# A change to a kernel

A Trainium2 kernel in raw Bass. Each change is traced through the code before it is run; then its result is given, and at the end why.

## The inputs

The reference program's inputs, by name, type and shape:

~~~text
x: float32 [12500, 32]
src: int32 [412500]
dst: int32 [412500]
edge_type_86: int32 [412500]
L0_gnn_attn_w: float32 [64]
L1_gnn_weight: float32 [16, 32, 32]
L1_gnn_w_comp: float32 [86, 16]
L1_gnn_self_loop_weight: float32 [32, 32]
L1_gnn_A1_w: float32 [32, 32]
L1_gnn_A1_b: float32 [32]
L1_gnn_A2_w: float32 [32, 32]
L1_gnn_A2_b: float32 [32]
L1_gnn_rel_emb: float32 [86, 32]
~~~

## The kernel

This version passes the check below. Parts that the changes do not touch are left out, as marked.

~~~python
from contextlib import ExitStack
import concourse.bass as bass
from concourse import mybir
fp32 = mybir.dt.float32
bf16 = mybir.dt.bfloat16
fp16 = mybir.dt.float16
u32 = mybir.dt.uint32
ALU = mybir.AluOpType
ACT = mybir.ActivationFunctionType
AX = mybir.AxisListType
P = 128
N, D, E = 12500, 32, 412500
RELS, BASES = 86, 16
J = 98
NP = P * J
K = 62
GROUPS = 52
T = K * GROUPS
EP = P * T
EB = 512
NEB = EP // EB
SB = 14
SH = SB // 2
K1 = 24
# ... lines 25 to 30 stand in the diff
W0 = D + 2
R8 = 16
RP = -(-RELS // R8)
SLOTS = RP * R8
X1 = R8
M1 = X1 + 2 * D
W1 = M1 + R8 * D
STORED = (RP - 1) * W1 + M1 + (RELS - (RP - 1) * R8) * D
CN = 3 * D + SLOTS
CHUNKS = 7
TB = 3
JQ = J // CHUNKS
WC = RELS * D + CN
# ... lines 44 to 57 left out
assert 2 * (GROUPS - NB + 1) == J and PB == R8 and GROUPS1 % 2 == 0 and 0 < KT < K1
assert J == LOWS * (HIGHS - 1) + TALL and COLS0 % BATCH == 0 and 2 * BATCH <= PC - AHEAD0 + 1 and HIGHS <= R8
assert E <= EP and T * (P - 1) < E and N <= NP and EP % EB == 0 and J % SB == 0
class Order:
    def __init__(self, engine, sem):
        self.engine, self.sem, self.count = engine, sem, 0
    def done(self, ins):
        ins.then_inc(self.sem, 1)
        self.count += 1
        self.engine.wait_ge(self.sem, self.count)
def build(nc, x, src, dst, etype, attn_w, weight, w_comp, self_w, a1_w, a1_b, a2_w, a2_b, rel_emb, out):
    def dram(name, shape, dt=fp32):
        return nc.dram_tensor(name, shape, dt, kind="Internal").ap()
    src_d = dram("src_padded", (EP, 1), u32)
    row_d = dram("row_of_edge", (EP, 1), u32)
    rel_d = dram("relation_in_row", (EP, 1), u32)
    dst_d = dram("dst_float", (EP, 1))
    last_d = dram("last_dst_of_block", (NEB,))
    end_d = dram("end_of_partition", (1 + P,))
    feat0_d = dram("layer0_rows", (NP, F0))
    sdst_d = dram("dst_scores", (NP, 1))
    z0_d = dram("dst_score_at_starts", (EP, 1))
# ... lines 80 to 85 stand in the diff
        def sb(name, shape, dt=fp32):
            return ctx.enter_context(nc.sbuf_tensor(name, shape, dt))
        def sem(name):
            return ctx.enter_context(nc.semaphore(name))
# ... lines 90 to 92 left out
        agg = sb("aggregate_nodes", [P, J, W0])
        yhat = agg[:, :, :].rearrange("p j c -> p (j c)")[:, 0:J * D].rearrange("p (j c) -> p j c", c=D)
        shared = sb("weights_and_zeros", [P, WC + 3 * WC // 2 + K * D // 2])
        wall = shared[0:D + 1, 0:WC]
# ... lines 97 to 102 left out
        basis = shared[0:BASES, WC + WC // 2:WC + WC // 2 + D * D]
        comp_t = sb("w_comp_t", [BASES, RELS])
        rel_t = sb("rel_emb_t", [D, RELS])
        a1b = sb("a1_and_bias", [D, D + 1])
        wattn = sb("attention_weights", [P, 2 * D])
        ident = sb("identity", [P, P])
        nid_u = sb("node_id_u", [P, J], u32)
        nid = sb("node_id", [P, J])
        kcnt = sb("block_of_node", [P, J])
        kblk = sb("block_index", [P, J], u32)
# ... lines 113 to 118 left out
        scat = sb("start_index", [P, J], u32)
        last = sb("last_edge_index", [P, J], u32)
        idx = sb("edge_row_index", [P, NB, K], u32)
        one = sb("chunk_scalars", [P, 16])
        first_u = sb("first_dst_index", [P, 1], u32)
        cedge_u = sb("first_segment_end_index", [P, 1], u32)
        cbase_u = sb("chunk_base_u", [P, 1], u32)
        prev, cnt, full, thr, cbase, cedge, y0init, mnew, mcar, e1, e2, cneg = (one[:, i:i + 1] for i in range(12))
        ylast = sb("last_y_hat", [P, D])
        code_u = sb("code_u", [P, PC], u32)
        high_u = sb("high_u", [P, PC], u32)
        code = sb("code", [P, 2, PC], fp16)
        identh = sb("identity_h", [P, P], fp16)
        lowid_u = sb("low_id_u", [P, LOWS], u32)
# ... lines 133 to 138 stand in the diff
        cfix = sb("carry_fixed", [P, 2 * D])
        cnb = sb("carry_back", [P, 2, D + 1])
        LOW = 25800
        AW = LOW + T
        arena = sb("arena", [P, AW])
        sdst_e = arena[:, LOW:AW]
        def view(at, shape, dt=None):
# ... lines 146 to 159 left out
        def take(shape, dt=None):
            v = view(place_at[0], shape, dt)
            n = 1
            for size in shape:
                n *= size
            place_at[0] += n
            return v
        srci, eti, dsti, dstf = (view(i * T, [T], dt) for i, dt in enumerate((u32, u32, u32, None)))
# ... lines 168 to 171 left out
        par = view(4 * T + NEB, [T], u32)
        sq0 = sdst_e[:, 0:J * D].rearrange("p (j c) -> p j c", c=D)
        rowi = eti
# ... lines 175 to 178 left out
        feat0 = agg[:, :, :].rearrange("p j c -> p (j c)")[:, 0:J * F0].rearrange("p (j c) -> p j c", c=F0)
        r0 = take([K, W0])
        r0t = take([D + 1, K + 1])
        x0x = take([D + 1, K + 1])
        e0 = take([K])
        el0 = take([K])
        neg0 = take([K])
        tm0 = take([K])
        d0 = take([2 * K])
        m0 = take([2, K + 1])
        ct = take([3 * P])
        cy = take([P])
        cn = take([P])
        cd = take([2 * P])
        cf = take([P])
        onehot = [take([LOWS, BATCH * P // 2], bf16) for _ in range(2)]
        tparts = [take([LOWS, TW // 2], bf16) for _ in range(2)]
# ... lines 196 to 201 left out
        high0 = [spare0[:, i * PC * HIGHS:(i + 1) * PC * HIGHS].rearrange("p (k a) -> p k a", a=HIGHS) for i in range(2)]
        tab = agg[:, :, :].rearrange("p j c -> p (j c)")[:, 0:J * F0].rearrange("p (j c) -> p j c", c=F0)
        tb = view(0, [TB, RP, W1])
# ... lines 205 to 210 stand in the diff
        g1 = take([2, K1, W1])
        z1, r1, r1t, contx, r1t_tail, contx_tail = (
            shared[:, at:at + n].rearrange("p (a b) -> p a b", b=b) for at, n, b in (
                (0, K1 * D, D), (K1 * D, 2 * K1 * D, 2 * D), (3 * K1 * D, D * (K1 + 1), K1 + 1),
                (4 * K1 * D + D, D * (K1 + 1), K1 + 1), (5 * K1 * D + 2 * D, D * (KT + 1), KT + 1),
                (5 * K1 * D + KT * D + 3 * D, D * (KT + 1), KT + 1)))
        lg = take([K1])
        av = take([K1])
        spare = h[:, :, :].rearrange("p j c -> p (j c)")
        pr = spare[:, 0:K1 * (D + R8)].rearrange("p (k c) -> p k c", c=D + R8)
# ... lines 221 to 226 stand in the diff
        by_column = ps[:, 0:7, :].rearrange("p b c -> p (b c)")
        hrow = by_column[:, 0:T].bitcast(u32)
        z0p = by_column[:, 0:T]
# ... lines 230 to 232 left out
        codes = ps[:, 4, 0:BATCH * P // 2].bitcast(fp16)
        neg0p, slope0 = (ps[:, 5, i * K:(i + 1) * K] for i in range(2))
        sum0 = ps[:, 5, 2 * K:3 * K + 1]
        x0b = sum0[:, 1:]
        found = [ps[:, 6 + i, 0:HIGHS * FP] for i in range(2)]
        zp = ps[:, 0:2, :].rearrange("p b c -> p (b c)")[:, 0:D * (K1 + 1)].rearrange("p (c k) -> p c k", k=K1 + 1)
        msp = zp
        zp_tail = ps[:, 0:2, :].rearrange("p b c -> p (b c)")[:, 0:D * (KT + 1)].rearrange(
            "p (c k) -> p c k", k=KT + 1)
        relp = [ps[:, 4 + i, 0:K1] for i in range(2)]
        which = ps[:, 6, 0:K1 * R8].rearrange("p (k a) -> p k a", a=R8)
# ... lines 244 to 249 stand in the diff
        s_w = sem("s_w")
        s_pool_init = sem("s_pool_init")
        s_set = sem("s_set")
# ... lines 253 to 315 left out
        s_agg0 = [sem(f"s_agg0_{i}") for i in range(-(-(J - TB - 1) // (2 * TB)) + 1)]
        s_h1 = sem("s_h1")
# ... lines 318 to 323 left out
        s_pbank = sem("s_pbank")
        s_ev_act = sem("s_ev_act")
        s_ev_dve = sem("s_ev_dve")
# ... lines 327 to 332 stand in the diff
        s_g1 = [sem(f"s_g1_{i}") for i in range(2)]
        s_g1_free = sem("s_g1_free")
        s_z1 = sem("s_z1")
# ... lines 336 to 346 left out
        s_agg1 = [sem(f"s_agg1_{i}") for i in range(J // JQ)]
        s_out = sem("s_out")
        s_out_d = sem("s_out_d")
        STEP = 2 * TB
        ready = [0] + list(range(TB + 1, J - 1, STEP)) + [J]
        PARTS = len(ready) - 1
# ... lines 353 to 359 stand in the diff
        whole = P - 1
        cuts = [(0, 112), (112, 124), (124, 127)]
        e_rest, n_rest = E - whole * T, N - whole * J
# ... lines 363 to 370 left out
        def spread(ap, shape):
            return ap.unsqueeze(len(ap.shape)).to_broadcast(shape)
        block = ctx.enter_context(nc.Block())
        @block.sync
        def _(sp):
# ... lines 376 to 383 left out
            def load_edges(tile, ap, landed):
                ap = ap.bitcast(u32)
# ... lines 386 to 389 left out
            load_edges(srci, src, s_src_in)
# ... lines 391 to 393 left out
            load_edges(eti, etype, s_in)
            sp.wait_ge(s_src_in, 4 * 16)
            src_c = src_d.rearrange("(p t) c -> p (t c)", t=T)
            sp.dma_start(src_c, srci).then_inc(s_src_d, 16)
# ... lines 398 to 413 left out
            sp.dma_start(basis.rearrange("b (i o) -> b i o", o=D), weight).then_inc(s_w, 16)
# ... lines 415 to 420 left out
            sp.dma_start(wall[0:D, RELS * D + D:RELS * D + 2 * D], self_w).then_inc(s_w, 16)
            for i, (w, bias) in enumerate(((a1_w, a1_b), (a2_w, a2_b))):
# ... lines 423 to 425 left out
                sp.dma_start(wall[D:D + 1, at:at + D], bias.rearrange("(a b) -> a b", a=1)).then_inc(s_w, 16)
# ... lines 427 to 432 left out
            sp.dma_start(rel_d.rearrange("(p t) c -> p (t c)", t=T), par).then_inc(s_index_d, 16)
# ... lines 434 to 445 left out
            for i, part in enumerate((high, middle, low)):
                sp.dma_start(wbias[i:i + 1, :], part[D:D + 1, RELS * D:WC]).then_inc(s_wplaced, 16)
# ... lines 448 to 454 left out
            def store0(b, g, turn):
# ... lines 456 to 461 left out
                sp.dma_start(z1_h[:, bass.ds(g * 2, 2), :], zeros[:, :].unsqueeze(1).to_broadcast([P, 2, K * D // 2])) \
                    .then_inc(s_zero1_d, 16)
            t_j = table_d.rearrange("(p j r) c -> p j (r c)", j=J, r=RP)
            def clear_unused(g):
                sp.dma_start(t_j[:, bass.ds(g * 2, 2), STORED:RP * W1],
                             zeros[:, 0:RP * W1 - STORED].unsqueeze(1).to_broadcast([P, 2, RP * W1 - STORED])) \
                    .then_inc(s_zero1_d, 16)
            for it in range(0, QUADS - 1):
                for b in range(NB):
                    store0(b, NB * it + b, it + 1)
                    clear_unused(NB * it + b)
            for b in range(NB):
                store0(b, GROUPS - NB + b, QUADS)
                if b == 0:
                    clear_unused(GROUPS - NB)
# ... lines 477 to 483 stand in the diff
                             tb[:, b, :, :].rearrange("p r c -> p (r c)")[:, 0:STORED]).then_inc(s_tb[b], 16)
            store_table(0, 0)
            for it in range(0, (J - 1) // TB):
                for u in range(TB):
                    store_table((u + 1) % TB, TB * it + u + 1)
                    sp.wait_ge(s_tb[u], 16 * (it + 1))
                    sp.sem_inc(s_tb_free, 1)
            store_table((J - 1) % TB, J - 1)
            sp.dma_start(yhat_d.rearrange("(p j) c -> p j c", j=J), yhat).then_inc(s_yhat_d, 16)
# ... lines 493 to 499 stand in the diff
            def load1(at, k=K1):
                sp.dma_start(z1[:, 0:k, :], z1_c[:, bass.ds(at, k), :]).then_inc(s_z1, 16)
            def load_rel(b, at, k=K1):
# ... lines 503 to 508 left out
            load1(0)
            for b in range(2):
                load_rel(b, b * K1)
            for it in range(0, PAIRS1 - 1):
# ... lines 513 to 526 stand in the diff
            sp.wait_ge(s_zp, GROUPS1)
            load1(GROUPS1 * K1, KT)
            store1(1, GROUPS1 - 1, PAIRS1)
            store1(0, GROUPS1, PAIRS1 + 1, KT)
            stores = 0
            for q in range(J // JQ):
                sp.wait_ge(s_out, q + 1)
                at = slice(q * JQ, (q + 1) * JQ)
# ... lines 535 to 537 left out
                n = min(n_rest - q * JQ, JQ)
                if n > 0:
                    at = slice(q * JQ, q * JQ + n)
                    sp.dma_start(out[whole * J:N, :].rearrange("(p j) c -> p j c", p=1)[:, at, :],
                                 xt[whole:P, at, :]).then_inc(s_out_d, 16)
                    stores += 1
            sp.wait_ge(s_out_d, stores * 16)
            sp.wait_ge(s_zero1_d, ZEROED)
            sp.wait_ge(s_feat0_d, 16)
# ... lines 547 to 552 stand in the diff
                pool.indirect_dma_start(tile, None, table, bass.IndirectOffsetOnAxis(ap=index, axis=0)) \
                    .then_inc(done, 16)
            pool.iota(nid_u[:, :], [[1, J]], base=0, channel_multiplier=J).then_inc(s_pool_init, 1)
            pool.iota(cbase_u[:, :], [[0, 1]], base=0, channel_multiplier=T).then_inc(s_pool_init, 1)
            pool.iota(rel_u[:, :], [[1, R8]], base=0, channel_multiplier=0).then_inc(s_pool_init, 1)
            pool.iota(lowid_u[:, :], [[P, LOWS]], base=0, channel_multiplier=1).then_inc(s_pool_init, 1)
            pool.memset(ident[:, :], 0.0).then_inc(s_pool_init, 1)
            pool.wait_ge(s_pool_init, 5)
            pool.affine_select(out=ident[:, :], in_=ident[:, :], compare_op=ALU.not_equal, fill=1.0,
                               base=0, pattern=[[-1, P]], channel_multiplier=1).then_inc(s_pool_init, 1)
            pool.wait_ge(s_feat0_d, 16)
            def first0(b, lo=0, hi=K):
                pool.wait_ge(s_idx_first, 1)
                for k in range(lo, hi):
                    gather(g0[b][:, k, :], feat0_d, idx[:, b, k:k + 1], s_g0[b])
# ... lines 568 to 575 left out
            for j in range(J):
                if j % SH == 0 and j >= SB:
                    pool.wait_ge(s_blk_used, j // SH - 1)
                gather(blocks[:, j % SB, :], dst_b, kblk[:, j:j + 1], s_blk[j // SH % 2])
# ... lines 580 to 589 left out
            gather(y0init, sdst_d, first_u[:, 0:1], s_y0init)
# ... lines 591 to 593 left out
            for it in range(1, QUADS):
                for b in range(NB):
                    pool.wait_ge(s_idx0[b], 16 * it)
                    pool.wait_ge(s_g0_free, NB * it + b - 1)
                    pool.nop(nofuse=True)
                    for k in range(KP):
                        gather(g0[b][:, k, :], feat0_d, idx[:, b, k:k + 1], s_g0[b])
            def fix(rows, width, all_stored, groups, turn):
                pool.wait_ge(all_stored, groups + 1)
                gather(crow[:, 0:width], rows, cedge_u[:, 0:1], s_crow)
# ... lines 604 to 608 left out
            for j in range(AHEAD):
                gather(agg[:, j, :], r0_d, last[:, j:j + 1], s_agg0[part_of[j]])
            pool.wait_ge(s_zero1_d, ZEROED)
            for j in range(J):
                for i in range(j + AHEAD, min(j + AHEAD + 1, J)):
                    gather(agg[:, i, :], r0_d, last[:, i:i + 1], s_agg0[part_of[i]])
                pool.wait_ge(s_ev_act, 6 * j + 12)
# ... lines 616 to 626 stand in the diff
                    gather(ylast[:, :], yhat_d, first_u[:, 0:1], s_yinit)
            for it in range(1, PAIRS1):
                for b in range(2):
# ... lines 630 to 636 stand in the diff
            for k in range(KT):
                gather(g1[:, 0, k, :], table_d, idx[:, 0, k:k + 1], s_g1[0])
            fix(r1_d, 2 * D, s_r1_free, GROUPS1 + 1, 2)
            for j in range(J):
                gather(sums1[:, j, :], r1_d, last[:, j:j + 1], s_agg1[j // JQ])
        @block.scalar
        def _(act):
# ... lines 644 to 650 left out
            act.activation(dstf, dsti, ACT.Copy).then_inc(s_dstf, 1)
            act.wait_ge(s_pool_init, 6)
            act.activation(identb[:, :], ident[:, :], ACT.Copy).then_inc(s_identb, 1)
            act.wait_ge(s_wps, 1)
            per = 5
            for q in range(0, D, per):
                n = min(per, D - q)
                act.activation(wall[0:D, 0:RELS * D].rearrange("i (r o) -> i o r", o=D)[:, q:q + n, :],
                               ps[0:D, q // per, 0:n * RELS].rearrange("i (o r) -> i o r", r=RELS),
                               ACT.Copy).then_inc(s_wrel, 1)
            act.activation(wall[:, RELS * D + 3 * D:RELS * D + 3 * D + RELS], ps[0:D + 1, 6, 2 * RELS:3 * RELS], ACT.Copy).then_inc(s_wrel, 1)
            act.wait_ge(s_wrel, 8)
            act.wait_ge(s_w, 160)
            act.activation(rest, wall[:, :], ACT.Copy).then_inc(s_wrel, 1)
            act.wait_ge(s_wparts, 1)
            act.wait_ge(s_z0, 16)
            act.activation(z0p, z0, ACT.Copy).then_inc(s_z0p, 1)
            def soft0(g, u):
# ... lines 669 to 671 left out
                act.activation(x0x[:, :, 1:K + 1], d0[:, 0:K].unsqueeze(1).to_broadcast([P, D + 1, K]), ACT.Exp) \
                    .then_inc(s_x0, 1)
                act.wait_ge(s_r0_free, g + 1)
                act.activation(r0[:, :, D + 1], m0[:, b, 1:K + 1], ACT.Copy)
                act.wait_ge(s_scan0, g + 1)
                act.activation(r0[:, :, 0:D + 1], by_edge(r0t), ACT.Copy).then_inc(s_r0, 1)
            for it in range(0, QUADS - 1):
                for u in range(NB):
                    soft0(NB * it + u, u)
# ... lines 681 to 685 left out
            act.activation(one[:, 9:11], one[:, 9:11], ACT.Exp).then_inc(s_cex, 1)
            def root(c):
                at = slice(ready[c], ready[c + 1])
                act.wait_ge(s_sqrt_in, 1 + c)
                act.activation(rstd[:, at], small[:, at], ACT.Sqrt).then_inc(s_sqrt, 1)
            root(0)
            act.sem_inc(s_ev_act, 6)
            def take_transposed(b):
                act.activation(hT[:, b, :], ps[:, 7, 0:2 * P], ACT.Copy).then_inc(s_hT, 1)
            act.wait_ge(s_tp, 1)
            take_transposed(0)
            def slot(n, b):
                act.wait_ge(s_tp, n + 2)
                act.wait_ge(s_pnode, n + 1)
                take_transposed((b + 1) % TB)
                act.wait_ge(s_tb_free, n + 1)
                for q in (0, 2, 4):
                    act.wait_ge(s_pbank, 6 * n + q + 1)
                    act.activation(tb[:, b, q, M1:W1], ps[:, q, :], ACT.Copy).then_inc(s_ev_act, 1)
                act.wait_ge(s_pnode, n + 2)
                act.activation(tb[:, b, :, X1:M1], ps[:, 6, 0:2 * D].unsqueeze(1).to_broadcast([P, RP, 2 * D]),
                               ACT.Copy).then_inc(s_ev_act, 1)
                act.activation(tb[:, b, :, 0:X1], ps[:, 6, 3 * D:CN].rearrange("p (r a) -> p r a", a=R8),
                               ACT.Copy).then_inc(s_ev_act, 1)
# ... lines 710 to 719 stand in the diff
                        slot(cols[c] + TB * it + u, u)
                for u in range(count % TB):
                    slot(cols[c] + count // TB * TB + u, u)
            def relation(b, turn, k=K1):
                act.wait_ge(s_rel[b], 16 * turn)
                act.activation(relp[b][:, 0:k], rel[:, b, 0:k], ACT.Copy)
            def y_starts(g, k=K1, same=contx, y=zp):
                act.activation(same[:, :, 1:], cont[:, bass.ds(g * K1, k)].unsqueeze(1).to_broadcast([P, D, k]),
                               ACT.Copy)
# ... lines 729 to 748 stand in the diff
            edges1(GROUPS1 - 2, 0, PAIRS1)
            edges1(GROUPS1 - 1, 1, PAIRS1 + 1, k_next=KT, same=contx_tail, y=zp_tail)
            edges1(GROUPS1, 0, None, KT, r1t_tail)
        @block.tensor
        def _(pe):
# ... lines 754 to 756 left out
            for q in range(D):
                nc.tensor.matmul(ps[0:D, q // 5, q % 5 * RELS:(q % 5 + 1) * RELS], bas[:, :, q], comp_t[:, :],
                                 start=True, stop=True)
            nc.tensor.matmul(ps[0:D + 1, 6, 2 * RELS:3 * RELS], a1b[:, :], rel_t[:, :], start=True, stop=True) \
                .then_inc(s_wps, 1)
            pe.wait_ge(s_pool_init, 6)
            def spell(n):
                pe.wait_ge(s_code, (n * BATCH + BATCH - 1) // PC + 1)
                for c in range(BATCH):
                    g, i = divmod(n * BATCH + c, PC)
                    ins = nc.tensor.transpose(codes[:, c * P:(c + 1) * P],
                                              code[:, g % 2, i:i + 1].to_broadcast([P, P]), identh[:, :])
# ... lines 769 to 797 left out
            pe.wait_ge(s_h1, 1)
            pe.wait_ge(s_identb, 1)
            pe.wait_ge(s_wplaced, 9 * 16)
            def transpose_slot(n):
                parts = hsp[:, bass.ds(n, 1), :].rearrange("p a c -> p (a c)")
                for i in range(2):
                    ins = nc.tensor.matmul(ps[:, 7, i * P:(i + 1) * P], parts[:, i * P:(i + 1) * P], identb[:, :],
# ... lines 805 to 808 left out
            def slot(n, b):
# ... lines 810 to 812 left out
                for q in range(6):
# ... lines 814 to 817 left out
                    wide = min(PB, RELS - q * PB) * D
                    at = slice(q * 512, q * 512 + wide)
                    nc.tensor.matmul(ps[:, q, 0:wide], hT[:, b, 0:P], wa[:, at], start=True, stop=False)
                    nc.tensor.matmul(ps[:, q, 0:wide], hT[:, b, P:2 * P], wb[:, at], start=False, stop=True) \
                        .then_inc(s_pbank, 1)
                pe.wait_ge(s_ev_act, 6 * n + 6)
                at = slice(RELS * D, WC)
                nc.tensor.matmul(ps[:, 6, 0:CN], hT[:, b, 0:P], wa[:, at], start=True, stop=False)
                nc.tensor.matmul(ps[:, 6, 0:CN], hT[:, b, P:2 * P], wb[:, at], start=False, stop=False)
                nc.tensor.matmul(ps[:, 6, 0:CN], ones3[:, :], wbias[:, :], start=False, stop=True) \
                    .then_inc(s_pnode, 1)
            for c in range(PARTS):
                pe.wait_ge(s_h1, c + 1)
                count = cols[c + 1] - cols[c]
                for it in range(0, count // TB):
                    for u in range(TB):
# ... lines 834 to 839 stand in the diff
            ins.then_inc(s_ct, 1)
            pe.wait_ge(s_cback, 2)
            nc.tensor.transpose(ps[:, 1, 0:D], cn1[0:D, :], ident[0:D, 0:D]).then_inc(s_cb, 1)
        @block.vector
        def _(v):
# ... lines 845 to 848 left out
            v.memset(srci[:, pad:T], 0)
            v.memset(eti[:, pad:T], 0)
            v.memset(prev, -1.0)
            v.memset(dsti[:, pad:T], NP - 1).then_inc(s_set, 1)
            v.memset(zeros[:, :], 0.0)
            v.memset(ones3[:, :], 1.0)
            v.memset(wall[:, RELS * D + 3 * D + RELS:WC], 0.0)
            v.memset(wall[D:D + 1, RELS * D + D:RELS * D + 2 * D], 0.0)
            v.memset(wall[D:D + 1, 0:RELS * D], 0.0).then_inc(s_set, 1)
# ... lines 858 to 860 left out
            v.tensor_copy(lowid[:, :], lowid_u[:, :])
            done(v.tensor_copy(cbase, cbase_u[:, :]))
            roots = [0]
            def layer_norm(at, count, xc, sq, to):
                sm, wide = small[:, at], [P, count, D]
                done(v.tensor_reduce(sm, xt[:, at, :], AX.X, ALU.add))
                done(v.tensor_scalar(sm, sm, -1.0 / D, None, ALU.mult))
                done(v.tensor_tensor(xc, xt[:, at, :], spread(sm, wide), ALU.add))
                done(v.tensor_tensor(sq, xc, xc, ALU.mult))
                done(v.tensor_reduce(sm, sq, AX.X, ALU.add))
                v.tensor_scalar(sm, sm, 1.0 / D, EPS, ALU.mult, ALU.add).then_inc(s_sqrt_in, 1)
# ... lines 872 to 874 left out
                return v.scalar_tensor_tensor(out=to, in0=xc, scalar=0.0, in1=spread(sm, wide), op0=ALU.max,
                                              op1=ALU.mult)
            v.wait_ge(s_x, 5 * 16)
            h0 = feat0[:, :, H0:H0 + D]
            for at in halves:
                done(v.tensor_reduce(small[:, at], xt[:, at, :], AX.X, ALU.add))
                done(v.tensor_scalar(small[:, at], small[:, at], -1.0 / D, None, ALU.mult))
                v.tensor_tensor(h0[:, at, :], xt[:, at, :], spread(small[:, at], [P, J // 2, D]), ALU.add) \
                    .then_inc(s_centered, 1)
            for i, at in enumerate(halves):
                v.wait_ge(s_sq, i + 1)
                done(v.tensor_reduce(small[:, at], sq0[:, at, :], AX.X, ALU.add))
                v.tensor_scalar(small[:, at], small[:, at], 1.0 / D, EPS, ALU.mult, ALU.add).then_inc(s_var, 1)
            for i, at in enumerate(halves):
                v.wait_ge(s_std, i + 1)
                done(v.reciprocal(small[:, at], rstd[:, at]))
                done(v.scalar_tensor_tensor(out=h0[:, at, :], in0=h0[:, at, :], scalar=0.0,
# ... lines 892 to 897 stand in the diff
            weighted(0)
            v.tensor_reduce(feat0[:, :, S0], sq0, AX.X, ALU.add).then_inc(s_feat0, 1)
            v.wait_ge(s_feat0, 1)
            weighted(1)
            v.tensor_reduce(small[:, :], sq0, AX.X, ALU.add).then_inc(s_sdst, 1)
            v.wait_ge(s_sdst, 1)
            v.wait_ge(s_in, 8 * 16)
# ... lines 905 to 910 stand in the diff
            done(v.tensor_copy(nidp, nid[:, :]))
            v.wait_ge(s_samples, 16)
            for j in range(J):
# ... lines 914 to 919 left out
            v.tensor_tensor(cont[:, 1:T], dstf[:, 1:T], dstf[:, 0:T - 1], ALU.is_equal)
            done(v.tensor_scalar(junk, dstf, dstf[:, 0:1], None, ALU.is_equal, ALU.add, accum_out=cnt))
            v.wait_ge(s_prev, 16)
            done(v.tensor_tensor(cont[:, 0:1], dstf[:, 0:1], prev, ALU.is_equal))
            v.tensor_scalar(full, cnt, float(T), None, ALU.is_equal)
            done(v.tensor_tensor(cedge, cbase, cnt, ALU.add))
            v.tensor_tensor(thr, full, cont[:, 0:1], ALU.mult)
            done(v.tensor_scalar(cedge_u[:, :], cedge, -1.0, None, ALU.add))
            for q in range(J // SH):
                v.wait_ge(s_blk[q % 2], 16 * SH * (q // 2 + 1))
                at, half = slice(q * SH, (q + 1) * SH), q % 2 * SH
# ... lines 931 to 933 left out
                done(v.tensor_reduce(ccnt[:, at], le, AX.X, ALU.add))
            v.scalar_tensor_tensor(out=end[:, :], in0=kcnt[:, :], scalar=float(EB), in1=ccnt[:, :], op0=ALU.mult,
                                   op1=ALU.add).then_inc(s_end, 1)
            v.wait_ge(s_end, 1)
            def starts(at):
                done(v.tensor_tensor(nonempty[:, at], start[:, at], end[:, at], ALU.is_lt))
                done(v.tensor_scalar(kcnt[:, at], nonempty[:, at], -FAR, FAR, ALU.mult, ALU.add))
                v.tensor_tensor(scat[:, at], start[:, at], kcnt[:, at], ALU.add).then_inc(s_nodeidx, 1)
            done(v.tensor_copy(start[:, 1:J], end[:, 0:J - 1]))
            starts(slice(1, J))
            v.wait_ge(s_start, 16)
            done(v.tensor_scalar(last[:, :], end[:, :], -1.0, 0.0, ALU.add, ALU.max))
# ... lines 946 to 951 stand in the diff
            done(v.tensor_tensor(rest, rest, wb[0:D + 1, :], ALU.subtract))
            v.tensor_copy(wlow[:, :], rest).then_inc(s_wparts, 1)
            v.wait_ge(s_wparts, 1)
# ... lines 955 to 957 left out
            v.tensor_tensor_scan(sdst_e[:, 0:T], cont[:, :], z0p, y0init, ALU.mult, ALU.add).then_inc(s_sde, 1)
# ... lines 959 to 965 left out
            def scores0(g):
                u, b, at = g % NB, g % 2, bass.ds(g * K, K)
                done(v.tensor_scalar(neg0p, cont[:, at], BIG, -BIG, ALU.mult, ALU.add))
# ... lines 969 to 973 left out
                done(v.tensor_scalar(slope0, e0, SLOPE, None, ALU.mult))
# ... lines 975 to 980 left out
            def weigh0(g):
                v.wait_ge(s_x0, g + 1)
                v.tensor_tensor(by_edge(b0t), g0[g % NB][:, :, H0:H0 + D], spread(x0b, [P, K, D]), ALU.mult) \
# ... lines 984 to 1006 left out
            def pick(g, i):
# ... lines 1008 to 1010 left out
                v.tensor_tensor(picked[col % 2].rearrange("p c a -> p a c"), found[col % 2].rearrange("p (a c) -> p a c", c=FP),
                                spread(high0[g % 2][:, i, :], wide), ALU.mult).then_inc(s_picked, 1)
# ... lines 1013 to 1030 left out
            v.tensor_copy(identh[:, :], ident[:, :]).then_inc(s_parts0, 1)
# ... lines 1032 to 1055 left out
            v.tensor_scalar(cin[:, 2, :], thr.to_broadcast([P, F]), BIG, -BIG, ALU.mult, ALU.add).then_inc(s_cin, 1)
# ... lines 1057 to 1079 left out
            done(v.tensor_scalar(crow[:, 0:F], crow[:, 0:F], e1, None, ALU.mult))
            v.tensor_copy(cfix[:, F:F + 1], mnew)
            v.scalar_tensor_tensor(out=cfix[:, 0:F], in0=cnb[:, 0, :], scalar=e2, in1=crow[:, 0:F], op0=ALU.mult,
# ... lines 1083 to 1085 left out
            def finish(q):
                at, count = slice(ready[q], ready[q + 1]), ready[q + 1] - ready[q]
                wide = [P, count, D]
                xc, sq = centered[:, 0:count, :], squares[:, 0:count, :]
                v.wait_ge(s_agg0[q], 16 * count)
                done(v.reciprocal(small[:, at], agg[:, at, D]))
                done(v.tensor_tensor(small[:, at], small[:, at], nonempty[:, at], ALU.mult))
                done(v.tensor_tensor(sq, agg[:, at, 0:D], spread(small[:, at], wide), ALU.mult))
                done(v.tensor_tensor(xt[:, at, :], xt[:, at, :], sq, ALU.add))
                done(layer_norm(at, count, xc, sq, h[:, at, :]))
                blocks8 = hsp[:, at, :].rearrange("p j (a c) -> p j a c", c=D)
                def place(first, copies, part):
                    return v.tensor_copy(blocks8[:, :, first:first + copies, :],
                                         part.unsqueeze(2).to_broadcast([P, count, copies, D]))
                done(place(0, 3, h[:, at, :]))
                done(v.tensor_tensor(xc, h[:, at, :], blocks8[:, :, 0, :], ALU.subtract))
                done(place(3, 3, xc))
                done(v.tensor_tensor(sq, xc, blocks8[:, :, 3, :], ALU.subtract))
                place(6, 2, sq).then_inc(s_h1, 1)
                v.wait_ge(s_h1, q + 1)
            finish(0)
            v.memset(one[:, 13:14], 0.0).then_inc(s_tb_free, TB)
            v.memset(one[:, 14:15], 0.0).then_inc(s_ev_dve, 3)
            def slot(n, b):
                v.wait_ge(s_tb_free, n + 1)
                for q in (1, 3, 5):
                    wide = min(PB, RELS - q * PB) * D
# ... lines 1113 to 1135 stand in the diff
                v.wait_ge(s_z1_used, g + 1)
                v.tensor_copy(ylast[:, :], y[:, :, k])
                v.tensor_tensor(which[:, 0:k, :], spread(relp[b][:, 0:k], [P, k, R8]),
                                slots[:, :].unsqueeze(1).to_broadcast([P, k, R8]), ALU.is_equal)
# ... lines 1140 to 1145 stand in the diff
                done(v.tensor_tensor(part[:, :, 0:D], rows[:, :, X1:X1 + D], by_edge(y), ALU.mult))
                v.tensor_reduce(lg[:, 0:k], part, AX.X, ALU.add).then_inc(s_lg, 1)
                v.tensor_copy(y[:, :, 0], r1t[:, :, K1])
                for i in range(4):
                    half = (R8 >> (i + 1)) * D
                    v.nop(nofuse=True)
                    done(v.copy_predicated(rows[:, :, M1:M1 + half], spread(bits[i][:, 0:k], [P, k, half]),
                                           rows[:, :, M1 + half:M1 + 2 * half]))
                v.wait_ge(s_th, g + 1)
                done(v.tensor_scalar(avp[:, 0:k], th[:, 0:k], 0.0, None, ALU.max))
                v.wait_ge(s_self, g + 1)
                v.tensor_tensor(by_edge(y), rows[:, :, M1:M1 + D], spread(avp[:, 0:k], [P, k, D]), ALU.mult) \
                    .then_inc(s_g1_free, 1)
# ... lines 1159 to 1169 stand in the diff
            v.wait_ge(s_ct, 2)
            done(v.tensor_copy(ct1[0:D, :], ps[0:D, 0, 0:2 * P]))
            v.tensor_tensor_scan(cn1[0:D, 1:P], ct1[0:D, P:P + C], ct1[0:D, 0:C], 0.0, ALU.mult, ALU.add) \
                .then_inc(s_cback, 1)
            v.wait_ge(s_cb, 2)
            done(v.tensor_copy(cnb[:, 0, 0:D], ps[:, 1, 0:D]))
            v.wait_ge(s_crow, 32)
            v.tensor_copy(cfix[:, D:2 * D], crow[:, D:2 * D])
            v.scalar_tensor_tensor(out=cfix[:, 0:D], in0=cnb[:, 0, 0:D], scalar=cont[:, 0:1], in1=crow[:, 0:D],
                                   op0=ALU.mult, op1=ALU.add).then_inc(s_cfix, 1)
            for q in range(J // JQ):
                at = slice(q * JQ, (q + 1) * JQ)
                v.wait_ge(s_agg1[q], 16 * JQ)
                total = sums1[:, at, 0:D]
                done(v.tensor_tensor(total, total, sums1[:, at, D:2 * D], ALU.add))
                done(v.tensor_tensor(total, total, spread(nonempty[:, at], [P, JQ, D]), ALU.mult))
# ... lines 1186 to 1203 left out
~~~

## The check

Each version is built for the chip and then run in the instruction-level simulator with its race detector on. The run must end, and the outputs must be finite and agree with the reference within bounds. A version can fail by a data race, a semaphore race, a deadlock, NaN or inf, wrong values, a read of memory that it has not written, or a refusal by the build. The simulator fills memory that was never written with NaN and refuses most reads of bytes that still belong to an earlier tile.

## Change 1, to the kernel above

~~~diff
--- before.py
+++ after.py
@@ -25,6 +25,7 @@
 GROUPS1 = T // K1
 PAIRS1 = GROUPS1 // 2
 KT = T - GROUPS1 * K1
+KG = K1 - 1
 NB = 4
 QUADS = GROUPS // NB
 F0 = D + 1
@@ -80,6 +81,8 @@
     r0_d = dram("layer0_scans", (EP, W0))
     table_d = dram("layer1_rows", (NP * RP, W1))
     yhat_d = dram("y_hat", (NP, D))
+    h1_d = dram("h1_rows", (NP, D))
+    xb_d = dram("h1_of_built_edges", (P * GROUPS1, D))
     z1_d = dram("y_hat_at_starts", (EP, D))
     r1_d = dram("layer1_scans", (EP, 2 * D))
     with ExitStack() as ctx:
@@ -133,6 +136,9 @@
         lowid = sb("low_id", [P, LOWS])
         rel_u = sb("slot_u", [P, R8], u32)
         slots = sb("slot", [P, R8])
+        src_b = sb("src_of_built_edges", [P, GROUPS1], u32)
+        code_b = sb("relation_of_built_edges", [P, GROUPS1], fp16)
+        wn = sb("node_weights", [D + 1, 2 * D])
         rel = sb("relation_of_edge", [P, 2, K1], u32)
         crow = sb("carry_row", [P, 2 * D])
         cin = sb("carry_in", [P, 3, D + 1])
@@ -205,6 +211,7 @@
         place_at[0] = TB * RP * W1
         hsp = take([J + 1, P], bf16)
         hT = take([TB, P], bf16)
+        x1s = take([GROUPS1, D])
         centered = zeros[:, 0:JQ * D].rearrange("p (j c) -> p j c", c=D)
         squares = zeros[:, JQ * D:2 * JQ * D].rearrange("p (j c) -> p j c", c=D)
         place_at[0] = 0
@@ -221,6 +228,17 @@
         ct1 = spare[:, K1 * (D + R8):K1 * (D + R8) + 2 * P]
         cn1 = spare[:, K1 * (D + R8) + 2 * P:K1 * (D + R8) + 3 * P]
         sums1 = view(0, [J, 2 * D])
+        built = agg[:, :, :].rearrange("p j c -> p (j c)")
+        wbas = built[0:D, 0:BASES * D]
+        wrel = built[0:RELS, BASES * D:BASES * D + BASES + D]
+        at_x = BASES * D + BASES + D
+        xT = built[0:D + 1, at_x:at_x + P]
+        which_r = built[0:RELS, at_x + P:at_x + 2 * P]
+        by_base = built[:, at_x + 2 * P:at_x + 2 * P + BASES * D].rearrange("p (o b) -> p o b", b=BASES)
+        at_x += 2 * P + BASES * D
+        by_rel = built[:, at_x:at_x + D]
+        xb = built[:, at_x + D:at_x + 3 * D].rearrange("p (a c) -> p a c", c=D)
+        coef = built[:, at_x + 3 * D:at_x + 4 * D + BASES]
         ps = ctx.enter_context(nc.psum_tensor("ps", [P, 8, 512], fp32))
         counted = ps[:, 6:8, :].rearrange("p b c -> p (b c)")[:, 0:NEB]
         nidp = ps[:, 7, 512 - J:512]
@@ -244,6 +262,12 @@
         bits = [ps[:, 6, K1 * R8 + i * K1:K1 * R8 + (i + 1) * K1].bitcast(u32) for i in range(4)]
         avp = ps[:, 7, K1:2 * K1]
         th = ps[:, 7, 0:K1]
+        based = ps[:, 2, 0:BASES * D]
+        codes_r = ps[0:RELS, 2, 0:P // 2].bitcast(fp16)
+        codes_rp = ps[:, 2, 0:P // 2].bitcast(fp16)
+        xTp = ps[0:D, 3, 0:P]
+        noded = ps[:, 3, P:P + 2 * D]
+        coefp = ps[:, 3, P + 2 * D:P + 3 * D + BASES]
         s_in = sem("s_in")
         s_src_in = sem("s_src_in")
         s_x = sem("s_x")
@@ -327,6 +351,17 @@
         s_tb = [sem(f"s_tb{i}") for i in range(TB)]
         s_tb_free = sem("s_tb_free")
         s_yhat_d = sem("s_yhat_d")
+        s_h1_d = sem("s_h1_d")
+        s_x1 = sem("s_x1")
+        s_xb_d = sem("s_xb_d")
+        s_xb = [sem(f"s_xb{i}") for i in range(2)]
+        s_we = sem("s_we")
+        s_bt = sem("s_bt")
+        s_xT = sem("s_xT")
+        s_which_r = sem("s_which_r")
+        s_based = sem("s_based")
+        s_fill = sem("s_fill")
+        s_built = sem("s_built")
         s_z1_d = sem("s_z1_d")
         s_yinit = sem("s_yinit")
         s_idx1 = [sem(f"s_idx1_{i}") for i in range(2)]
@@ -353,7 +388,10 @@
         part_of = [q for q in range(PARTS) for _ in range(ready[q], ready[q + 1])]
         cols = [0] + [r - 1 for r in ready[1:-1]] + [J]
         assert all(c % TB == 0 for c in cols[:-1]) and max(b - a for a, b in zip(ready, ready[1:])) <= JQ
-        AHEAD = 2 * JQ
+        AHEAD = J
+        upto = [min(2 * c, PARTS - 1) for c in range(PARTS)]
+        whole_h1 = next(c for c in range(PARTS) if upto[c] == PARTS - 1) + 1
+        EACH = -(-GROUPS1 // (J - cols[whole_h1]))
         ZEROED = 16 * (GROUPS + J // 2)
         INDEX, START = 10, 10
         halves = [slice(0, J // 2), slice(J // 2, J)]
@@ -477,7 +515,14 @@
             for b in range(2):
                 sp.wait_ge(s_g0[b], 16 * (K + KP * (QUADS - 1)))
                 sp.dma_start(idx[:, b, 0:K1], row_c[:, b * K1:(b + 1) * K1]).then_inc(s_idx1[b], 16)
+            def store_h1(c):
+                first = 0 if c == 1 else ready[upto[c - 2] + 1]
+                sp.wait_ge(s_h1, upto[c - 1] + 1)
+                at = slice(first, ready[upto[c - 1] + 1])
+                sp.dma_start(h1_d.rearrange("(p j) c -> p j c", j=J)[:, at, :], h[:, at, :]).then_inc(s_h1_d, 16)
             def store_table(b, n):
+                if n in cols[1:whole_h1 + 1]:
+                    store_h1(cols.index(n))
                 sp.wait_ge(s_ev_act, 6 * n + 12)
                 sp.wait_ge(s_ev_dve, 3 * n + 6)
                 sp.dma_start(t_j[:, bass.ds(n, 1), 0:STORED].rearrange("p a c -> p (a c)"),
@@ -493,7 +538,19 @@
             for b in range(TB):
                 sp.wait_ge(s_tb[b], 16 * len(range(b, J, TB)))
             sp.sem_inc(s_tb_free, 1)
+            sp.wait_ge(s_x1, 16 * GROUPS1)
+            xb_c = xb_d.rearrange("(p g) c -> p g c", g=GROUPS1)
+            sp.dma_start(xb_c, x1s).then_inc(s_xb_d, 16)
             sp.wait_ge(s_z1_d, 16 * J)
+            sp.wait_ge(s_yhat_d, 16)
+            sp.dma_start(wbas.rearrange("i (b o) -> i b o", o=D), weight.rearrange("b i o -> i b o")).then_inc(s_we, 16)
+            sp.dma_start(wrel[:, 0:BASES], w_comp).then_inc(s_we, 16)
+            sp.dma_start(wrel[:, BASES:BASES + D], rel_emb).then_inc(s_we, 16)
+            sp.wait_ge(s_xb_d, 16)
+            def load_x(g):
+                sp.dma_start(xb[:, g % 2, :], xb_c[:, g, :]).then_inc(s_xb[g % 2], 16)
+            load_x(0)
+            load_x(1)
             z1_c = z1_d.rearrange("(p t) c -> p t c", t=T)
             rel_c = rel_d.rearrange("(p t) c -> p (t c)", t=T)
             r1_c = r1_d.rearrange("(p t) c -> p t c", t=T)
@@ -513,14 +570,16 @@
                 for b in range(2):
                     sp.wait_ge(s_zp, 2 * it + b + 1)
                     load1((2 * it + b + 1) * K1)
-                    sp.wait_ge(s_g1[b], 16 * K1 * (it + 1))
+                    sp.wait_ge(s_g1[b], 16 * KG * (it + 1))
                     sp.dma_start(idx[:, b, 0:K1], row_c[:, bass.ds((2 * it + b + 2) * K1, K1)]) \
                         .then_inc(s_idx1[b], 16)
                     store1(b, 2 * it + b, it + 1)
                     load_rel(b, (2 * it + b + 2) * K1)
+                    sp.wait_ge(s_bt, 2 * it + b + 1)
+                    load_x(2 * it + b + 2)
             sp.wait_ge(s_zp, GROUPS1 - 1)
             load1((GROUPS1 - 1) * K1)
-            sp.wait_ge(s_g1[0], 16 * K1 * PAIRS1)
+            sp.wait_ge(s_g1[0], 16 * KG * PAIRS1)
             sp.dma_start(idx[:, 0, 0:KT], row_c[:, GROUPS1 * K1:T]).then_inc(s_idx1[0], 16)
             store1(0, GROUPS1 - 2, PAIRS1)
             load_rel(0, GROUPS1 * K1, KT)
@@ -547,6 +606,7 @@
             sp.wait_ge(s_sdst_d, 16)
             sp.wait_ge(s_yhat_d, 16)
             sp.wait_ge(s_cfix_d, 32)
+            sp.wait_ge(s_h1_d, 16 * whole_h1)
         @block.gpsimd
         def _(pool):
             def gather(tile, table, index, done):
@@ -616,11 +676,17 @@
                 pool.indirect_dma_start(z1_d, bass.IndirectOffsetOnAxis(ap=scat[:, j:j + 1], axis=0),
                                         yhat[:, j, :], None, bounds_check=EP - 1, oob_is_err=False) \
                     .then_inc(s_z1_d, 16)
+                if j >= cols[whole_h1]:
+                    pool.wait_ge(s_h1_d, 16 * whole_h1)
+                    for g in range((j - cols[whole_h1]) * EACH, min((j - cols[whole_h1] + 1) * EACH, GROUPS1)):
+                        gather(x1s[:, g, :], h1_d, src_b[:, g:g + 1], s_x1)
             pool.wait_ge(s_tb_free, J + TB - 1)
             for b in range(2):
                 pool.wait_ge(s_idx1[b], 16)
                 pool.wait_ge(s_g1_free, b + 1)
-                for k in range(K1):
+                if b == 1:
+                    pool.wait_ge(s_xb_d, 16)
+                for k in range(KG):
                     gather(g1[:, b, k, :], table_d, idx[:, b, k:k + 1], s_g1[b])
                 if b == 0:
                     pool.wait_ge(s_yhat_d, 16)
@@ -630,7 +696,7 @@
                     pool.wait_ge(s_idx1[b], 16 * (it + 1))
                     pool.wait_ge(s_g1_free, 2 * it + b + 1)
                     pool.nop(nofuse=True)
-                    for k in range(K1):
+                    for k in range(KG):
                         gather(g1[:, b, k, :], table_d, idx[:, b, k:k + 1], s_g1[b])
             pool.wait_ge(s_idx1[0], 16 * (PAIRS1 + 1))
             pool.wait_ge(s_g1_free, GROUPS1 + 1)
@@ -710,10 +776,8 @@
                 act.activation(yhat[:, bass.ds(n, 1), :].rearrange("p a c -> p (a c)"), ps[:, 6, 2 * D:3 * D],
                                ACT.Copy).then_inc(s_ev_act, 1)
             for c in range(PARTS):
-                if c == 1:
-                    root(1)
-                if 1 <= c < PARTS - 1:
-                    root(c + 1)
+                for q in range(upto[c - 1] + 1, upto[c] + 1) if c > 0 else ():
+                    root(q)
                 count = cols[c + 1] - cols[c]
                 for it in range(0, count // TB):
                     for u in range(TB):
@@ -729,20 +793,35 @@
                 act.activation(y[:, :, 0], ylast[:, :], ACT.Copy)
                 act.wait_ge(s_z1, 16 * (g + 1))
                 act.activation(by_edge(y), z1[:, 0:k, :], ACT.Copy).then_inc(s_zp, 1)
+            def turn_x(g):
+                act.wait_ge(s_bt, g + 1)
+                act.activation(xT[0:D, :], xTp, ACT.Copy).then_inc(s_xT, 1)
+            def fill(g):
+                act.wait_ge(s_based, g + 1)
+                act.wait_ge(s_g1_free, g + 1)
+                act.activation(coef, coefp, ACT.Copy)
+                act.activation(g1[:, g % 2, KG, X1:M1], noded, ACT.Copy).then_inc(s_fill, 1)
             def edges1(g, b, turn, k=K1, scanned=r1t, k_next=K1, same=contx, y=zp):
+                if g + 1 < GROUPS1:
+                    turn_x(g + 1)
                 act.wait_ge(s_lg, g + 1)
                 act.activation(th[:, 0:k], lg[:, 0:k], ACT.Tanh, scale=float(D) ** -0.5).then_inc(s_th, 1)
                 act.wait_ge(s_r1_free, g + 1)
                 act.activation(r1[:, 0:k, D:2 * D], g1[:, b, 0:k, X1 + D:M1], ACT.Copy).then_inc(s_self, 1)
                 if turn is not None:
                     relation(1 - b, turn, k_next)
+                if g + 1 < GROUPS1:
+                    fill(g + 1)
                 act.wait_ge(s_scan1, g + 1)
                 if turn is not None:
                     y_starts(g + 1, k_next, same, y)
                 act.activation(r1[:, 0:k, 0:D], by_edge(scanned), ACT.Copy).then_inc(s_r1, 1)
             act.wait_ge(s_yl, 1)
+            act.wait_ge(s_tb_free, J + TB - 1)
             relation(0, 1)
             y_starts(0)
+            turn_x(0)
+            fill(0)
             for it in range(0, PAIRS1 - 1):
                 edges1(2 * it, 0, it + 1)
                 edges1(2 * it + 1, 1, it + 2)
@@ -834,6 +913,21 @@
                         slot(cols[c] + TB * it + u, u)
                 for u in range(count % TB):
                     slot(cols[c] + count // TB * TB + u, u)
+            def base(g):
+                pe.wait_ge(s_xb[g % 2], 16 * (g // 2 + 1))
+                if g > 0:
+                    pe.wait_ge(s_built, g)
+                nc.tensor.transpose(xTp, xb[:, g % 2, :], ident[:, :])
+                nc.tensor.transpose(codes_rp, code_b[:, g:g + 1].to_broadcast([P, P]), identh[:, :]).then_inc(s_bt, 1)
+                pe.wait_ge(s_xT, g + 1)
+                pe.wait_ge(s_which_r, g + 1)
+                nc.tensor.matmul(based, xT[0:D, :], wbas.rearrange("i (b o) -> i o b", o=D), start=True, stop=True)
+                nc.tensor.matmul(noded, xT[:, :], wn[:, :], start=True, stop=True)
+                nc.tensor.matmul(coefp, which_r, wrel, start=True, stop=True) \
+                    .then_inc(s_based, 1)
+            pe.wait_ge(s_we, 48)
+            for g in range(GROUPS1):
+                base(g)
             pe.wait_ge(s_cin, 2)
             for i in range(2):
                 ins = nc.tensor.transpose(ps[0:D, 0, i * P:(i + 1) * P], cin[:, i, 0:D], ident[:, :])
@@ -892,6 +986,8 @@
                                             in1=spread(small[:, at], [P, J // 2, D]), op0=ALU.max, op1=ALU.mult))
             v.wait_ge(s_src_in, 4 * 16)
             v.tensor_copy(idx[:, :, :].rearrange("p b k -> p (b k)"), srci[:, 0:NB * K]).then_inc(s_idx_first, 1)
+            built_at = slice(KG, GROUPS1 * K1, K1)
+            v.tensor_copy(src_b[:, :], srci[:, built_at])
             def weighted(half):
                 w = wattn[:, half * D:(half + 1) * D].unsqueeze(1).to_broadcast([P, J, D])
                 done(v.tensor_tensor(sq0, h0, w, ALU.mult))
@@ -905,6 +1001,8 @@
             v.wait_ge(s_src_d, 16)
             done(v.tensor_scalar(hrow, eti, 4, None, ALU.logical_shift_right))
             done(v.scalar_tensor_tensor(out=par, in0=hrow, scalar=-float(R8), in1=eti, op0=ALU.mult, op1=ALU.add))
+            v.tensor_copy(code_b[:, :], eti[:, built_at])
+            done(v.memset(par[:, built_at], 0))
             v.scalar_tensor_tensor(out=rowi, in0=srci, scalar=float(RP), in1=hrow, op0=ALU.mult, op1=ALU.add) \
                 .then_inc(s_row, 1)
             v.wait_ge(s_row, 1)
@@ -946,6 +1044,7 @@
             starts(slice(0, 1))
             v.wait_ge(s_w, 160)
             v.wait_ge(s_wrel, 9)
+            v.tensor_copy(wn[:, :], wall[:, RELS * D:RELS * D + 2 * D])
             done(v.tensor_copy(wa[0:D + 1, :], rest))
             done(v.tensor_tensor(rest, rest, wa[0:D + 1, :], ALU.subtract))
             done(v.tensor_copy(wb[0:D + 1, :], rest))
@@ -1113,23 +1212,36 @@
                     v.wait_ge(s_pbank, 6 * n + q + 1)
                     v.tensor_copy(tb[:, b, q, M1:M1 + wide], ps[:, q, 0:wide]).then_inc(s_ev_dve, 1)
             for c in range(PARTS):
-                if c == 1:
-                    finish(1)
-                if 1 <= c < PARTS - 1:
-                    finish(c + 1)
+                for q in range(upto[c - 1] + 1, upto[c] + 1) if c > 0 else ():
+                    finish(q)
                 count = cols[c + 1] - cols[c]
                 for it in range(0, count // TB):
                     for u in range(TB):
                         slot(cols[c] + TB * it + u, u)
                 for u in range(count % TB):
                     slot(cols[c] + count // TB * TB + u, u)
-            v.memset(one[:, 15:16], 0.0).then_inc(s_g1_free, 2)
+            v.wait_ge(s_tb_free, J + TB - 1)
+            v.memset(g1[:, :, KG, 0:X1], 0.0)
+            v.wait_ge(s_z1_d, 16 * J)
+            v.wait_ge(s_yhat_d, 16)
+            v.memset(xT[D:D + 1, :], 1.0).then_inc(s_g1_free, 2)
             v.wait_ge(s_yinit, 16)
             v.memset(contx_tail[:, :, 0:1], 0.0)
             v.memset(contx[:, :, 0:1], 0.0).then_inc(s_yl, 1)
             v.memset(r1t[:, :, K1:K1 + 1], 0.0).then_inc(s_r1_free, 1)
             v.wait_ge(s_r1_free, 1)
             v.wait_ge(s_g1_free, 2)
+            def mark_relation(g):
+                v.wait_ge(s_bt, g + 1)
+                v.tensor_scalar(which_r, codes_r, lowid[0:RELS, 0:1], None, ALU.is_equal).then_inc(s_which_r, 1)
+            def build_row(g):
+                v.wait_ge(s_fill, g + 1)
+                v.tensor_tensor(by_base, based.rearrange("p (o b) -> p o b", b=BASES),
+                                coef[:, 0:BASES].unsqueeze(1).to_broadcast([P, D, BASES]), ALU.mult)
+                done(v.tensor_tensor(by_rel, g1[:, g % 2, KG, X1:X1 + D], coef[:, BASES:BASES + D], ALU.mult))
+                v.tensor_reduce(g1[:, g % 2, KG, M1:M1 + D], by_base, AX.X, ALU.add)
+                v.tensor_reduce(g1[:, g % 2, KG, 0:1], by_rel, AX.X, ALU.add).then_inc(s_built, 1)
+                v.wait_ge(s_built, g + 1)
             def messages(g, b, landed, k=K1, y=zp, same=contx, scanned=r1t):
                 v.wait_ge(s_zp, g + 1)
                 v.tensor_tensor_scan(flat(y), flat(same), flat(y), 0.0, ALU.mult, ALU.add).then_inc(s_z1_used, 1)
@@ -1140,6 +1252,8 @@
                 for i in range(3):
                     v.tensor_scalar(bits[i][:, 0:k], rel[:, b, 0:k], R8 >> (i + 1), None, ALU.bitwise_and)
                 done(v.tensor_scalar(bits[3][:, 0:k], rel[:, b, 0:k], 1, None, ALU.bitwise_and))
+                if g + 1 < GROUPS1:
+                    mark_relation(g + 1)
                 v.wait_ge(s_g1[b], landed)
                 rows, part = g1[:, b, 0:k, :], pr[:, 0:k, :]
                 v.tensor_tensor(part[:, :, D:D + R8], rows[:, :, 0:X1], which[:, 0:k, :], ALU.mult)
@@ -1159,11 +1273,15 @@
                 v.wait_ge(s_g1_free, g + 3)
                 v.tensor_tensor_scan(flat(scanned), flat(same), flat(y), 0.0, ALU.mult, ALU.add).then_inc(s_scan1, 1)
                 v.wait_ge(s_scan1, g + 1)
+                if g + 1 < GROUPS1:
+                    build_row(g + 1)
                 v.wait_ge(s_r1, g + 1)
+            mark_relation(0)
+            build_row(0)
             for it in range(0, PAIRS1):
                 for b in range(2):
-                    messages(2 * it + b, b, 16 * K1 * (it + 1))
-            messages(GROUPS1, 0, 16 * (K1 * PAIRS1 + KT), KT, zp_tail, contx_tail, r1t_tail)
+                    messages(2 * it + b, b, 16 * KG * (it + 1))
+            messages(GROUPS1, 0, 16 * (KG * PAIRS1 + KT), KT, zp_tail, contx_tail, r1t_tail)
             v.tensor_copy(cin[:, 0, 0:D], r1t_tail[:, :, KT])
             v.tensor_copy(cin[:, 1, 0:D], thr.to_broadcast([P, D])).then_inc(s_cin, 1)
             v.memset(cn1[0:D, 0:1], 0.0)
~~~

### Trace

1. The diff, hunk by hunk.
- Constants: `KG = K1 - 1`. DRAM gains `h1_d` and `xb_d`. SBUF gains `src_b`, `code_b` and `wn`.
- Arena: `x1s = take([GROUPS1, D])` follows `hT`. `built` is a view of `agg` that holds `wbas`, `wrel`, `xT`, `which_r`, `by_base`, `by_rel`, `xb` and `coef`.
- PSUM: `based` and `codes_r` in bank 2, `xTp`, `noded` and `coefp` in bank 3. Eleven semaphore names are new.
- Schedule: `AHEAD = J`, `upto`, `whole_h1`, `EACH`.
- sync: `store_h1`, the store of `x1s`, the loads of `wbas`, `wrel` and `xb`, and `KG` counts.
- gpsimd: gathers of `x1s`, 23 table rows per group.
- scalar: `turn_x`, `fill`, and `root` in bursts.
- tensor: `base(g)`.
- vector: `src_b`, `code_b`, zeroed `par` columns, `wn`, `finish` in bursts, a memset of `g1[:, :, KG, 0:X1]`, `mark_relation`, `build_row`.

2. Numbers. T = 3224, GROUPS1 = 134, PAIRS1 = 67, KT = 8, KG = 23. W1 = 16 + 64 + 512 = 592 and RP = 6. `ready` = 0, 4, 10, ..., 94, 98, so PARTS = 17. `cols` = 0, 3, 9, ..., 93, 98. `upto` = 0, 2, 4, ..., 16 from c = 8 on, `whole_h1` = 9, `cols[9]` = 51, EACH = ceil(134/47) = 3.

3. Can the `finish`/`root` bursts deadlock? At c = 1 vector runs `finish(1)` and `finish(2)` while scalar runs `root(1)` and `root(2)`. At c = 2 both take 3 and 4, and at c = 8 both take 15 and 16. Each pair comes before the same slots, in the same order. PE asks for `s_h1` >= c + 1, and at least that many parts are finished. No cycle appears.

4. Does `AHEAD = J` let a gather into `agg` hit `yhat`? `yhat` slot n starts at word 32n, below agg column n at 34n. All 98 gathers are issued before the scatter loop. Yhat slot n reaches words below 32n+32, so columns up to about n. For n = 3..8, parts 0 to 2 (columns 0..15) have been finished, each after its own `s_agg0` wait. Slots 0..2 touch columns 0..2, covered by `finish(0)`. The overwritten columns are already consumed.

5. Is `h1_d` complete before `gather(x1s..., h1_d, ...)`? SP calls `store_h1(c)` at n = 3, 9, ..., 51. c = 1 stores columns 0..3, c = 2 stores columns 4..15 after `s_h1` >= 3, and c = 9 stores the last part after `s_h1` >= 17. Nine stores give 144, and the pool waits for 16*9. The column ranges tile 0..98. SP at n = 51 needs only `finish(16)`, which runs at c = 8 before slot 45. Good.

6. Where does `x1s` lie? `place_at[0] = TB * RP * W1` = 10656. `hsp` takes 99*128 = 12672, up to 23328. `hT` takes 3*128, up to 23712. `x1s` takes 134*32 = 4288, so it spans words 23712..28000. This fits in AW = 29024. It runs into `sdst_e`, but layer 0 scores are done by then.

7. What else covers those words? After `place_at[0] = 0`, `g1 = take([2, K1, W1])` spans 0..28416. Buffer 1 begins at 14208, so it overlaps all of `x1s`. For the table gathers, b = 0 ends below 14208 and b = 1 is preceded by `pool.wait_ge(s_xb_d, 16)`, so both of those are separated from `x1s`.

8. The new memset is another writer: `v.memset(g1[:, :, KG, 0:X1], 0.0)`. For b = 0 it writes 23*592 = 13616..13632, inside old `hsp`, which PE has finished reading once the table slots are stored. For b = 1 it writes 14208 + 13616 = 27824..27840. Relative to `x1s` that is 4112..4128, which is row g = 128, columns 16..31.

9. What orders that memset with `x1s`? Its gate is `v.wait_ge(s_tb_free, J + TB - 1)`, that is 100. Increments are 3 from the vector memset, 96 from the SP loop (32 trips of 3), and 1 from `sp.sem_inc(s_tb_free, 1)` after the `s_tb` waits. That last increment comes on SP before `sp.wait_ge(s_x1, 16 * GROUPS1)` and before `sp.dma_start(xb_c, x1s)`. So the store that reads word 27824 is issued after the very increment that frees the memset, and no wait on vector names `s_x1` or `s_xb_d`. The later `s_z1_d` and `s_yhat_d` waits stand behind the memset in vector's order.

10. Could the gather at least be ordered? g = 128 is gathered at j = 51 + 42 = 93 on the pool queue, signalling only `s_x1`. The final `s_tb_free` increment depends on `s_tb`, `s_ev_act` and `s_ev_dve`, none of which follows `s_x1`. The memset is therefore unordered against both the gather's write and the store's read. By the Trainium skill's DMA page, only a completion semaphore orders a DMA's bytes, and none is waited on here. If the memset lands between them, half of h for edge 128 of every partition is zeroed.

11. `built` over `yhat`: words 0..1504. SP loads it after `s_z1_d` and `s_yhat_d`, and the memset of `xT[D]` waits on both. `xT[0:D]` needs `s_bt`, which needs `s_xb`. These writes are covered.

12. PSUM banks 2 and 3. PE writes `codes_rp` and `xTp`. Vector reads bank 2 and scalar reads bank 3 after `s_bt`; PE writes `based`, `noded` and `coefp` only after `s_xT` and `s_which_r`. Scalar then reads bank 3 after `s_based`, and vector reads `based` after `s_fill`. PE reuses them after `s_built` >= g. `by_base` has one PSUM input, which is legal. `which_r` uses K = 86 on both operands, also legal.

13. Counts: `messages` waits 16*23*(it+1), matching 23 gathers. The tail is 16*(23*67+8) for buffer 0, matching. SP's `s_g1` waits match too. `fill(1)` writes `g1[1, 23]` only after `base(1)`, hence after `s_xb_d`.

14. Weighing: the vector memset of `g1[1, 23, 0:16]` shares 16 words per partition with `x1s` row 128, while its gate is raised before the store of `x1s` is issued. The missing order holds on every schedule, so the race detector should meet it first. Wrong values are only a possible consequence. The remaining new accesses close. The residual doubt is the omitted body of `view`, whose word offsets the `take` arithmetic assumes. The forecast is a data race.

Verdict before the run: it fails with a data race (chance of passing: 8 in 100).

### Result

The version failed with a data race.

~~~text
RaceCondition: Single-core race (core 0)
WRITE(arena) without proper synchronization with prior op READ(arena) that updates s_xb_d to 16, but this WRITE only waited on s_xb_d >= 0. The prior op is SDMA packets on HWDGE queue of SP (qSPDynamicHW) engines 0,1,2,3,4,5,6,7,8,9,10,11,12,13,14,15 (#365 on engine 0).
Prior Instruction I-995 :  SP DMACopy wait:S[s_x1]>=2144 out=[dt.float32@h1_of_built_edges_set:[[4288, 128], [1, 4288]]] in=[dt.float32@arena_set+23712:[[29024, 128], [1, 4288]]] queue=qSPDynamicHW mode=Copy oob_is_err=True cce_op=AluOpType.bypass single_packet=False ant_dge_precooked=True  update:S[s_xb_d]+=16
Current Instruction I-56778 : DVE Memset wait:S[s_tb_free]>=100 out=[dt.float32@arena_set+13616:[[29024, 128], [14208, 2], [1, 16]]] mode=Const constant=0 
~~~

## Trying a fix

Steps 7 to 10 found this fault. I-56778 is the memset of `g1[:, :, KG, 0:X1]`, waiting only on `s_tb_free` >= 100; I-995 is the store reading 4288 words from 23712. The second block, 27824 to 27840, lies inside them. The repair must make vector wait for `s_xb_d` >= 16 first.

~~~diff
--- before.py
+++ after.py
@@ -1222,4 +1222,5 @@
                     slot(cols[c] + count // TB * TB + u, u)
             v.wait_ge(s_tb_free, J + TB - 1)
+            v.wait_ge(s_xb_d, 16)
             v.memset(g1[:, :, KG, 0:X1], 0.0)
             v.wait_ge(s_z1_d, 16 * J)
~~~

The full count of `s_xb_d` puts the memset after the store's read, and through `s_x1` after all 134 gathers. No cycle arises: SP and pool reach that store without `s_g1_free`, which vector raises later. No count changes. `fill(1)` reaches buffer 1 only behind `s_xb`, already ordered after `s_xb_d`. What remains is a second fault in the layer 1 code that this stop hid, or in a left-out line; a pass is likely. Chance of passing: 82 in 100.

The patched version passed the check.

The run confirms that the one added wait closes the reported race and that no other fault stops the check; the patched version was not run on a chip. It cures the fault. It also orders slightly more than the fault needs: `s_g1_free` now follows `s_xb_d`, so the first table gathers into buffer 0, which shares no word with `x1s`, also wait for the store.

## Why change 1 failed

The rule that decides the case comes from the message: a compute instruction's write over bytes that an earlier DMA reads has to be ordered, directly or through other waits, after that DMA's completion, and here `s_xb_d` had only been waited to 0. The Trainium skill's DMA page agrees that only the full count shows a DMA to be complete.

Before the change nothing needed this wait: there was no `x1s`, and vector did not write `g1` ahead of its first table gathers.

A chip is exposed too (not run): a memset that falls between the gather of row 128 and the store puts zeros into `xb_d`, hence wrong rows for one built edge per partition. A memset before that gather would only leave finite values in slots that `which` multiplies by zero.

The trace in hindsight. The forecast of a data race was right, and steps 8 and 9 decided it. Three details are false. Step 5: "c = 9 stores the last part"; it stores columns 88 to 97, parts 15 and 16. Step 10: "edge 128 of every partition"; row 128 is the built edge of group 128, edge 23 + 24*128 = 3095. Step 11: "words 0..1504"; `coef` ends at 1328 + 144 = 1472. The step 14 doubt about `view` is settled for these two tiles by the printed offsets. The race with the gather, step 10, is not in the message, and the patched version orders it through `s_x1` and `s_xb_d`.

To carry over. When a new buffer overlays a tile that a later phase reuses, compare the word range of every writer of that tile, small memsets included, and check that each writer that follows the buffer's use waits, directly or through other semaphores, for the completion of the buffer's last access. An increment raised before that access is issued does not give this order.
